# A change to a kernel

A Trainium2 kernel in Tile for eight cores. Each change is traced through the code before it is run; then its result is given, and at the end why.

## The inputs

From the reference program:

~~~python
kernel_name = 'mk_prb_d2_jaxref_r8_179cee'
~~~

The reference program's inputs, by name, type and shape, before any split over the cores:

~~~text
L0_attn_x: bfloat16 [4, 1024, 128]
L0_attn_w_kv_down: bfloat16 [128, 128]
L0_attn_w_kv_up: bfloat16 [128, 2048]
L0_attn_w_q: bfloat16 [128, 1024]
L0_attn_w_out: bfloat16 [1024, 128]
L0_ffn_w_gate: bfloat16 [352, 128]
L0_ffn_w_up: bfloat16 [352, 128]
L0_ffn_w_down: bfloat16 [128, 352]
L1_attn_wq: bfloat16 [128, 128]
L1_attn_bq: bfloat16 [128]
L1_attn_wk: bfloat16 [128, 128]
L1_attn_bk: bfloat16 [128]
L1_attn_wv: bfloat16 [128, 128]
L1_attn_bv: bfloat16 [128]
L1_attn_wo: bfloat16 [128, 128]
L1_attn_bo: bfloat16 [128]
L1_attn_rel_bias: bfloat16 [32, 16]
L1_ffn_W1: bfloat16 [512, 128]
L1_ffn_b1: bfloat16 [512]
L1_ffn_W2: bfloat16 [128, 512]
L1_ffn_b2: bfloat16 [128]
~~~

## The kernel

This version passes the check below. Parts that the changes do not touch are left out, as marked.

~~~python
import numpy as np
from concourse import bass, mybir
from concourse.libnrt import (
    PhysicalAddress,
    get_dma_mask_from_physical,
    logical_to_physical_core_id,
    TRN2_NUM_CORES_PER_NODE as NODE,
)
AF = mybir.ActivationFunctionType
ALU = mybir.AluOpType
AX = mybir.AxisListType
F32, F16, BF, U32, I32 = (mybir.dt.float32, mybir.dt.float16, mybir.dt.bfloat16, mybir.dt.uint32, mybir.dt.int32)
GROUPS = [list(range(8))]
NEG = -1.0e30
S8 = float(np.sqrt(8.0))
# ... lines 16 to 38 left out
def _n_engines(arm, src, dst):
    return bin(get_dma_mask_from_physical(_phys(arm, src), _phys(arm, dst))).count("1")
def _buckets():
    r = np.arange(-127, 257)
    n = r
    nf = np.maximum(n, 1).astype(np.float32)
    large = 16 + (np.log(nf / np.float32(16)) / np.float32(np.log(8.0)) * np.float32(16)).astype(np.int32)
    large = np.minimum(large, 31)
    return np.maximum(np.where(n < 16, n, large), 0)
def kernel(tc, ins, outs):
    nc = tc.nc
    out = outs[0]
    mm = nc.tensor.matmul
    V, A, G = nc.vector, nc.scalar, nc.gpsimd
    import ml_dtypes
    eye = np.eye(128)
    kk, qq = np.meshgrid(np.arange(128), np.arange(128), indexing="ij")
# ... lines 56 to 62 stand in the diff
        for h in range(8):
            sel[64 * p + h, h, :] = 1.0
    c_sel = nc.inline_tensor(sel.astype(np.float16), name="c_sel")
    bk = _buckets()
# ... lines 67 to 78 stand in the diff
    kR[0] = 1.0
    for r in range(3):
        qR[:, 1 + r, : 128 * (r + 1)] = 1.0
# ... lines 82 to 91 stand in the diff
    from contextlib import ExitStack
    with ExitStack() as es:
        cp = es.enter_context(tc.sbuf_pool(name="cp", bufs=1))
        wk2 = es.enter_context(tc.sbuf_pool(name="wk2", bufs=2))
        dr = es.enter_context(tc.tile_pool(name="dr", bufs=1, space=bass.MemoryType.DRAM))
        def T(shape, dt, name, tag=None):
            return cp.tile(shape, dt, name=name, tag=tag or name)
        pid_s = nc.sync.partition_id()
        h_s = pid_s % 2
        pid_v = nc.vector.partition_id()
        h_v = pid_v % 2
        xb = T([128, 8, 128], BF, "xb")
        xsrc = ins["L0_attn_x"][:, :, :].rearrange("b (t p) c -> p (b t) c", p=128)
        nc.sync.dma_start(out=xb[:, 0:4, :], in_=xsrc[:, 0:4, :])
# ... lines 106 to 108 left out
        wkvd = T([128, 128], BF, "wkvd")
        nc.scalar.dma_start(out=wkvd[:], in_=ins["L0_attn_w_kv_down"][:, :])
        wq0 = T([128, 512], BF, "wq0")
        nc.scalar.dma_start(out=wq0[:], in_=ins["L0_attn_w_q"][:, :])
        wkv = T([128, 2, 512], BF, "wkv")
# ... lines 114 to 116 left out
        cbf = T([128, 3, 128], BF, "cbf")
# ... lines 118 to 121 left out
        id32 = T([128, 128], F32, "id32")
        nc.sync.dma_start(out=id32[:], in_=c_f32[:, :])
        wgu = T([88, 4, 128], BF, "wgu")
        nc.sync.dma_start(out=wgu[:, 0:2, :], in_=ins["L0_ffn_w_gate"][:, :].rearrange("(a p) c -> p a c", p=88))
        nc.sync.dma_start(out=wgu[:, 2:4, :], in_=ins["L0_ffn_w_up"][:, :].rearrange("(a p) c -> p a c", p=88))
        wdn = T([128, 176], BF, "wdn")
        nc.sync.dma_start(out=wdn[:], in_=ins["L0_ffn_w_down"][:, :])
        wo0 = T([128, 4, 128], BF, "wo0")
        nc.sync.dma_start(out=wo0[:], in_=ins["L0_attn_w_out"][:, :].rearrange("(c p) n -> p c n", p=128))
        wl1raw = {}
        for nm in ("wq", "wk", "wv", "wo"):
            wl1raw[nm] = T([128, 128], BF, "l1" + nm)
            nc.sync.dma_start(out=wl1raw[nm][:], in_=ins["L1_attn_" + nm][:, :])
        rb = T([32, 16], BF, "rb")
# ... lines 136 to 151 stand in the diff
        nc.sync.dma_start(out=bqk[:, 0, :], in_=ins["L1_attn_bq"][:].unsqueeze(0))
        nc.sync.dma_start(out=bqk[:, 1, :], in_=ins["L1_attn_bk"][:].unsqueeze(0))
        wt1 = T([128, 4, 128], BF, "w1w")
        nc.sync.dma_start(out=wt1[:], in_=ins["L1_ffn_W1"][:, :].rearrange("(c p) n -> p c n", p=128))
        wt2 = T([128, 4, 128], BF, "w2w")
        nc.sync.dma_start(out=wt2[:], in_=ins["L1_ffn_W2"][:, :].rearrange("p (c n) -> p c n", c=4))
        b1 = T([128, 4], BF, "b1")
        bvc = T([128, 1], BF, "bvc")
        bob2 = T([1, 2, 128], BF, "bob2")
        with nc.allow_non_contiguous_dma(reason="bias columns"):
            nc.sync.dma_start(out=b1[:], in_=ins["L1_ffn_b1"][:].rearrange("(c p) -> p c", p=128))
            nc.sync.dma_start(out=bvc[:], in_=ins["L1_attn_bv"][:].unsqueeze(1))
        nc.sync.dma_start(out=bob2[:, 0, :], in_=ins["L1_attn_bo"][:].unsqueeze(0))
        nc.sync.dma_start(out=bob2[:, 1, :], in_=ins["L1_ffn_b2"][:].unsqueeze(0))
        rx = T([128, 8, 128], F16, "rx")
        gat = T([128, 8, 4, 128], BF, "gat")
        V.memset(gat[:], 0.0)
        ones32 = T([128, 128], F32, "ones32")
        G.memset(ones32[:], 1.0)
        mneg = [T([128, 128], F16, f"mneg{i}") for i in range(2)]
        for i in range(2):
            G.memset(mneg[i][:], 0.0)
        v0 = T([128, 8, 8, 65], F16, "v0")
        G.memset(v0[:, :, :, 64:65], 1.0)
        v1 = T([128, 8, 16, 32], F16, "v1")
        V.memset(v1[:], 0.0)
        G.memset(v1[:, :, :, 8:9], 1.0)
        mpad = [T([128, 2, 2, 4, 32], F16, f"mpad{i}") for i in range(2)]
        for i in range(2):
            G.memset(mpad[i][:], 0.0)
        def ln_stats(src, n, nm):
            st = T([128, n, 6], F32, nm + "st")
            mv = T([128, n, 2], F32, nm + "mv")
            for t in range(n):
                V.bn_stats(out=st[:, t, :], in_=src(t))
                V.bn_aggr(out=mv[:, t, :], in_=st[:, t, :])
            v = T([128, n], F32, nm + "v")
            V.tensor_scalar(out=v[:], in0=mv[:, :, 1], scalar1=1e-5, scalar2=None, op0=ALU.add)
            yi = T([128, n], I32, nm + "yi")
            V.tensor_scalar(out=yi[:], in0=v[:].bitcast(I32), scalar1=1, scalar2=None, op0=ALU.arith_shift_right)
            V.tensor_scalar(out=yi[:], in0=yi[:], scalar1=-1.0, scalar2=float(0x5F3759DF), op0=ALU.mult, op1=ALU.add)
            cur = yi[:].bitcast(F32)
            a = T([128, n], F32, nm + "a")
            for it in range(2):
                r = T([128, n], F32, f"{nm}r{it}")
                V.scalar_tensor_tensor(out=a[:], in0=cur, scalar=-0.5, in1=cur, op0=ALU.mult, op1=ALU.mult)
                V.tensor_tensor(out=a[:], in0=a[:], in1=v[:], op=ALU.mult)
                V.scalar_tensor_tensor(out=r[:], in0=a[:], scalar=1.5, in1=cur, op0=ALU.add, op1=ALU.mult)
                cur = r[:]
            return mv, r
        def quant(x3, P, nb, out3, nm):
# ... lines 203 to 205 left out
            def scale():
                am = T([P, nb], F32, nm + "am")
                V.tensor_reduce(out=am[:], in_=x3, axis=AX.X, op=ALU.max, apply_absolute_value=True)
                V.tensor_scalar(out=sc[:], in0=am[:], scalar1=float(np.float32(1.0 / 6.0)), scalar2=1e-12, op0=ALU.mult, op1=ALU.max)
                rc = T([P, nb], F32, nm + "rc")
                V.tensor_scalar(out=rc[:], in0=sc[:], scalar1=1.0 + 2.0**-22, scalar2=None, op0=ALU.mult)
                V.reciprocal(rc[:], rc[:])
                G.tensor_tensor(out=y[:], in0=x3, in1=bc(rc[:]), op=ALU.mult)
            def round_():
                K = wk2.tile([P, nb, 16], F32, tag="qK", name=nm + "K")
                V.tensor_scalar(out=K[:].bitcast(U32), in0=y[:].bitcast(U32), scalar1=EXPMASK, scalar2=None, op0=ALU.bitwise_and)
                V.tensor_scalar(out=K[:], in0=K[:], scalar1=1.0, scalar2=1.5 * 2.0**22, op0=ALU.max, op1=ALU.mult)
                V.tensor_tensor(out=y[:], in0=y[:], in1=K[:], op=ALU.add)
                G.tensor_tensor(out=y[:], in0=y[:], in1=K[:], op=ALU.subtract)
                G.tensor_tensor(out=out3, in0=y[:], in1=bc(sc[:]), op=ALU.mult)
            return scale, round_
        blk = lambda i: slice(128 * i, 128 * i + 128)
        def warm(o):
            n = o.shape[-1]
            mm(o, wq0[:, 0:128], wq0[:, 0:n], start=True, stop=True)
        with tc.collective(replica_groups=GROUPS, shared_outs=[rx[:], gat[:]], sems=5) as cc:
# ... lines 227 to 247 left out
            def norm0(n):
                mv, r = stats[n]
                for t in range(4):
                    V.tensor_scalar(out=xn16[:, 4 * n + t, :], in0=xb[:, 4 * n + t, :], scalar1=mv[:, t, 0:1], scalar2=r[:, t : t + 1], op0=ALU.subtract, op1=ALU.mult)
                for t in range(4):
                    G.tensor_scalar(out=xn[:, 4 * n + t, :], in0=xb[:, 4 * n + t, :], scalar1=mv[:, t, 0:1], scalar2=r[:, t : t + 1], op0=ALU.subtract, op1=ALU.mult)
            half = lambda n: slice(512 * n, 512 * n + 512)
            def front_t(n):
                pt = small("pxT", F16)
                for t in range(4):
                    nc.tensor.transpose(pt[:, blk(t)], xn16[:, 4 * n + t, :], id16[:])
                A.copy(out=xnT[:, half(n)], in_=pt[:, 0:512])
            def front_l(n):
                p = small("plat", tag="po")
                mm(p[:], wkvd[:], xnT[:, half(n)], start=True, stop=True)
                V.tensor_copy(latT[:, half(n)], p[:])
            def front_q(n, c):
                p = big("pq")
                for d in range(2):
                    mm(p[:, half(d)], wq0[:, blk(c + d)], xnT[:, half(n)], start=True, stop=True)
                A.mul(qT[:, c : c + 2, half(n)], p[:].rearrange("p (c n) -> p c n", c=2), 0.125)
            def front_k(n, c, eng):
                p = big("pk")
                for d in range(2):
                    mm(p[:, half(d)], wkv[:, 0, blk(c + d)], latT[:, half(n)], start=True, stop=True)
                (V.tensor_copy if eng is V else A.copy)(out=kT[:, c : c + 2, half(n)], in_=p[:].rearrange("p (c n) -> p c n", c=2))
            def front_v(t, eng):
                p = big("pv")
                for d in range(2):
                    mm(p[:, half(d)], latT[:, blk(t + d)], wkv[:, 1, :], start=True, stop=True)
                (V.tensor_copy if eng is V else A.copy)(out=v0[:, t : t + 2, :, 0:64], in_=p[:].rearrange("p (t h d) -> p t h d", t=2, h=8))
            def rows(par):
                return slice(64 * par, 64 * par + 64)
            def normalise(j, po, par, hs):
                V.reciprocal(rcs[:, j, 4 * par : 4 * par + 4], po[:, :, 64])
                V.tensor_tensor(out=o16s[j][:].rearrange("p a b d -> p (a b) d")[:, hs, :], in0=po[:, :, 0:64], in1=rcs[:, j, 4 * par : 4 * par + 4].unsqueeze(2).to_broadcast([128, 4, 64]), op=ALU.mult)
# ... lines 284 to 295 left out
            def true_max(j):
                mp = wk2.tile([128, 8, 8], F32, tag="mp", name="mp")
                for b in range(j + 1):
                    for par in range(2):
                        bl = true_banks(j, par)[b]
                        tl = big("s")
                        if b == 0:
                            mm(tl[:, 0:512], idbf, mskN.unsqueeze(1).to_broadcast([128, 4, 128]), start=True, stop=False)
                        for n, (h, i) in enumerate(bl):
                            mm(tl[:, blk(n)], qT[rows(par), h // 2, blk(j)], kT[rows(par), h // 2, blk(i)], start=(b > 0 and n == 0), stop=(n == 3))
                        t3 = tl[:, 0:512].rearrange("p (n k) -> p n k", n=4)
                        if b == 0:
                            V.tensor_reduce(out=mp[:, par::2, j], in_=t3, axis=AX.X, op=ALU.max)
                        else:
                            for n, (h, i) in enumerate(bl):
                                V.tensor_reduce(out=mp[:, h, i : i + 1], in_=tl[:, blk(n)], axis=AX.X, op=ALU.max)
# ... lines 312 to 315 left out
            def true_exp(j, mt):
                o16s[j] = wk2.tile([128, 2, 4, 64], F16, tag="o16", name="o16")
                for par in range(2):
# ... lines 319 to 321 left out
                    for b in range(j + 1):
                        bl = true_banks(j, par)[b]
                        tl = big("st")
                        if b == 0:
                            mm(tl[:, 0:512], idbf, mskT.unsqueeze(1).to_broadcast([128, 4, 128]), start=True, stop=False)
                        for n, (h, i) in enumerate(bl):
                            mm(tl[:, blk(n)], kT[rows(par), h // 2, blk(i)], qT[rows(par), h // 2, blk(j)], start=(b > 0 and n == 0), stop=False)
                        for n, (h, i) in enumerate(bl):
                            mm(tl[:, blk(n)], csel[rows(par), h, :], mt[rows(par), :], start=False, stop=(n == 3))
                        pu = wk2.tile([128, 512], BF, tag="put", bufs=8, name="put")
                        A.activation(pu[:], tl[:, 0:512], AF.Exp)
                        for n in range(4):
                            pus[bl[n]] = pu[:, blk(n)]
                    for c in range(4):
                        h = 2 * c + par
                        for i in range(j + 1):
                            mm(po3[:, c, :], pus[(h, i)], v0[:, i, h, :], start=(i == 0), stop=(i == j))
                    normalise(j, po3, par, slice(par, 8, 2))
                transpose_o(j)
            def transpose_o(j):
                p = small("poT", F16)
                for c in range(4):
                    nc.tensor.transpose(p[:, blk(c)], o16s[j][:, c // 2, 2 * (c % 2) : 2 * (c % 2) + 2, :].rearrange("p a b -> p (a b)") , id16[:])
# ... lines 345 to 347 left out
            def unit(j, c):
                w = 128 * (j + 1)
                tl = [big("st") for _ in range(2)]
                warm(tl[0][:, 0:512])
                for i in range(j + 1):
                    for par in range(2):
                        mm(tl[par][:, blk(i)], kT[rows(par), c, blk(i)], qT[rows(par), c, blk(j)], start=(i % 4 == 0), stop=(i % 4 == 3 or i == j))
                pu = pp0.tile([128, 2, w], BF, tag="pu", name="pu")
                for par in range(2):
                    h = 2 * c + par
                    A.activation(pu[:, par, :], tl[par][:, 0:w], AF.Exp, bias=nb[:, h : h + 1])
                G.affine_select(out=pu[:, :, 128 * j : w], in_=pu[:, :, 128 * j : w], pattern=[[0, 2], [1, 128]], compare_op=ALU.is_ge, fill=0.0, base=0, channel_multiplier=-1)
                pend.append((j, c, pu))
            def drain(n=0):
                while len(pend) > n:
                    j, c, pu = pend.pop(0)
# ... lines 364 to 368 left out
                    for par in range(2):
                        h = 2 * c + par
                        for i in range(j + 1):
                            mm(po3[:, 2 * (c % 2) + par, :], pu[:, par, blk(i)], v0[:, i, h, :], start=(i == 0), stop=(i == j))
                    if c % 2:
                        a = c // 2
                        normalise(j, po3, a, slice(4 * a, 4 * a + 4))
                    if c == 3:
                        late.append(j)
            late = []
            def attend(*todo):
                for j, c, *work in todo:
# ... lines 381 to 384 left out
                    if late and late[0] < j and c:
                        transpose_o(late.pop(0))
            def finish0(j):
                pf = small("pf")
                for c in range(4):
                    mm(pf[:, 0:128], oT[:, j, blk(c)], wo0[:, c, :], start=(c == 0), stop=False)
                for a in range(2):
                    mm(pf[:, 0:128], hqT[:, a, blk(j)], wdT[:, a, :], start=False, stop=(a == 1))
                V.tensor_copy(tx[:, j, :], pf[:, 0:128])
                G.tensor_tensor(out=xs[:, j, :], in0=xb[:, j, :], in1=tx[:, j, :], op=ALU.add)
# ... lines 395 to 405 left out
            def ffn_wdt():
                p = small("pwd", F16)
                for a in range(2):
                    nc.tensor.transpose(p[0:88, blk(a)], wdq[:, 88 * a : 88 * a + 88], id16[:])
# ... lines 410 to 416 left out
            def ffn_xt(n):
                xqT = fx["xqT", n] = wk2.tile([128, 512], F32, tag="xqT", bufs=1, name="xqT")
                p = small("pxq")
                for t in range(4):
                    nc.tensor.transpose(p[:, blk(t)], fx["xq", n][:, t, :], id32[:])
                V.tensor_copy(xqT[:], p[:])
                fx["hid", n] = wk2.tile([128, 4, 176], F32, tag="hid", bufs=1, name="hid")
            def ffn_gu(n, t):
# ... lines 425 to 427 left out
                for d in range(2):
                    mm(p3[:, d, 0:352], xqT[:, blk(t + d)], wguT[:], start=True, stop=True)
                th = wk2.tile([128, 2, 176], F32, tag="th", name="th")
                A.activation(th[:], p3[:, :, 0:176], AF.Tanh, scale=0.5)
                sg = wk2.tile([128, 2, 176], F32, tag="sg", name="sg")
                V.scalar_tensor_tensor(out=sg[:], in0=th[:], scalar=1.0, in1=p3[:, :, 0:176], op0=ALU.add, op1=ALU.mult)
                V.scalar_tensor_tensor(out=hid[:, t : t + 2, :], in0=sg[:], scalar=0.5, in1=p3[:, :, 176:352], op0=ALU.mult, op1=ALU.mult)
            def ffn_h(n):
                hq = fx["hq", n] = wk2.tile([128, 4, 176], F16, tag="hq", bufs=1, name="hq")
                fx["qh", n] = quant(fx["hid", n][:].rearrange("p a (n s) -> p (a n) s", s=16), 128, 44, hq[:].rearrange("p a (n s) -> p (a n) s", s=16), f"qh{n}")
                fx["qh", n][0]()
            def ffn_ht(n, a):
                p = small("phq", F16)
                for t in range(4):
# ... lines 442 to 448 stand in the diff
            def l1_weight(nm):
                p = small("pw" + nm, BF)
# ... lines 451 to 465 stand in the diff
                vec = T([16, 384], F16, "vec")
                V.tensor_copy(vec[:], p[0:16, 0:384])
                vd = dr.tile([16, 384], F16, name="vd")
                nc.sync.dma_start(out=vd[:], in_=vec[:])
# ... lines 470 to 484 stand in the diff
                def codes():
                    s1 = T([128, 1], F32, nm + "s1")
                    V.tensor_reduce(out=s1[:], in_=w[:].rearrange("p a b -> p (a b)"), axis=AX.X, op=ALU.add, apply_absolute_value=True)
                    p = small("pt" + nm)
                    mm(p[:, 0:1], ones32[:], s1[:], start=True, stop=True)
                    th = T([128, 2], F32, nm + "th")
                    V.tensor_scalar(out=th[:, 0:1], in0=p[:, 0:1], scalar1=1.0 / 65536.0, scalar2=1e-8, op0=ALU.mult, op1=ALU.max)
                    V.tensor_scalar(out=th[:, 0:1], in0=th[:, 0:1], scalar1=0.5, scalar2=None, op0=ALU.mult)
                    V.tensor_scalar(out=th[:, 1:2], in0=th[:, 0:1], scalar1=-1.0, scalar2=None, op0=ALU.mult)
                    V.tensor_scalar(out=a[:], in0=w[:], scalar1=th[:, 0:1], scalar2=None, op0=ALU.is_gt)
                    V.scalar_tensor_tensor(out=a[:], in0=w[:], scalar=th[:, 1:2], in1=a[:], op0=ALU.is_lt, op1=ALU.subtract)
                def turn():
                    p = small("pu" + nm, BF)
                    for c in range(4):
                        nc.tensor.transpose(p[:, blk(c)], a[:, c, :], idbf)
                    wts[nm] = T([128, 4, 128], BF, nm + "t")
                    V.tensor_scalar(out=wts[nm][:].rearrange("p a b -> p (a b)"), in0=p[:, 0:512], scalar1=-1.0, scalar2=None, op0=ALU.mult)
# ... lines 502 to 504 left out
            def l1_consts():
                b1f = wts["b1f"] = T([128, 4], F32, "b1f")
                G.tensor_copy(b1f[:], b1[:])
                p = small("pcr")
                mm(p[0:1, 0:128], bvc[:], wl1["wo"][:], start=True, stop=True)
                crow = wts["crow"] = T([1, 128], F32, "crow")
                V.tensor_tensor(out=crow[:], in0=p[0:1, 0:128], in1=bob2[:, 0, :], op=ALU.add)
                V.tensor_tensor(out=crow[:], in0=crow[:], in1=bob2[:, 1, :], op=ALU.add)
            nb = T([128, 8], F32, "nb")
            run = lambda f, *a: (lambda: f(*a))
            with order():
# ... lines 516 to 524 left out
                front_k(0, 2, A)
                mg0 = true_max(0)
                front_v(0, A)
# ... lines 528 to 534 left out
                V.tensor_scalar(out=dg[:], in0=id32[0:8, 0:8], scalar1=cmin[:, 0:1], scalar2=None, op0=ALU.mult)
                front_t(1)
                p = small("pcb")
                mm(p[:, 0:8], ones32[0:8, :], dg[:], start=True, stop=True)
                V.tensor_scalar(out=nb[:], in0=p[:, 0:8], scalar1=SHIFT, scalar2=None, op0=ALU.add)
                front_v(2, V)
                true_exp(0, mt0)
                attend(
# ... lines 543 to 553 left out
                    (3, 3, run(front_v, 6, A)),
# ... lines 555 to 566 left out
                    (7, 0, lambda: fx["qh", 1][1](), run(l1_weight, "wo"), tern1[0]),
# ... lines 568 to 576 left out
            w1t, w2t, b1f, crow = wts["w1"], wts["w2"], wts["b1f"], wts["crow"]
# ... lines 578 to 582 left out
            V.scalar_tensor_tensor(out=bad[:], in0=ext[:, 1:2], scalar=RC_LO, in1=bad[:], op0=ALU.is_lt, op1=ALU.add)
            p = small("pbad")
            mm(p[0:1, 0:1], bad[:], ones32[:, 0:1], start=True, stop=True)
# ... lines 586 to 596 left out
            ps1 = es.enter_context(tc.psum_pool(name="ps1", bufs=1, reuse_waits="tile"))
            pp1 = es.enter_context(tc.sbuf_pool(name="pp1", bufs=13))
            def big1(name="d", dt=F32):
                return ps1.tile([128, 1024 if dt == F32 else 2048], dt, tag="d", bufs=3, name=name)
            def misc(name, dt=F32):
                return ps1.tile([128, 512 if dt == F32 else 1024], dt, tag="m", bufs=1, name=name)
            x1 = T([128, 8, 128], F32, "x1", "x32")
            xm16 = T([128, 8, 128], F16, "xm16", "x16")
            xmT = T([128, 1024], F16, "xmT", "xT")
            q1 = T([128, 2, 4, 512], F16, "q1", "qT")
            k1 = T([128, 4, 1024], F16, "k1", "kT")
            g1 = T([128, 4, 512], BF, "g1")
            qaug = {}
            def ln1():
                mv, r = ln_stats(lambda t: x1[:, t, :], 8, "ln1")
                nmr = T([128, 8], F32, "nmr")
                V.scalar_tensor_tensor(out=nmr[:], in0=mv[:, :, 0], scalar=-1.0, in1=r[:], op0=ALU.mult, op1=ALU.mult)
                for t in range(4):
                    V.tensor_scalar(out=xm16[:, t, :], in0=x1[:, t, :], scalar1=mv[:, t, 0:1], scalar2=r[:, t : t + 1], op0=ALU.subtract, op1=ALU.mult)
                    A.activation(xm16[:, 4 + t, :], x1[:, 4 + t, :], AF.Identity, scale=r[:, 4 + t : 5 + t], bias=nmr[:, 4 + t : 5 + t])
                for n in range(2):
                    pt = (misc if n else big1)("pxmT", F16)
# ... lines 619 to 642 stand in the diff
                    mm(p[:, 512 * d : 512 * d + 512], w1t[:, c + d, :], xmT[:, 0:512], start=True, stop=True)
                for d in range(2):
                    A.activation(g1[:, c + d, :], p[:, 512 * d : 512 * d + 512], AF.Gelu, bias=b1f[:, c + d : c + d + 1])
            def values1():
                p = big1("pv1")
                for t in range(8):
                    mm(p[:, blk(t)], xmT[:, blk(t)], wl1["wv"][:], start=(t % 4 == 0), stop=(t % 4 == 3))
                A.copy(out=v1[:, :, :, 0:8], in_=p[:].rearrange("p (t h d) -> p t h d", t=8, h=16))
            def rw(i):
# ... lines 652 to 659 stand in the diff
            mps, pts, po1, o16s1 = {}, {}, {}, {}
            def maxes(d):
                s_, tt, v, n = d
                tp, g = steps[s_]
                t = 2 * tp + tt
                if (tt, v, n) == (0, 0, 0):
                    mps[s_] = wk2.tile([128, 2, 4, 2], F32, tag="mp1", name="mp1")
                tl = big1()
                bd = {t: "d", (t - 1) % 8: "s"}
                hit = [k for k in bd if k // 4 == n]
                def scores():
# ... lines 671 to 681 stand in the diff
                V.tensor_reduce(out=mpad[s_ % 2][:, v, :, v::2, 8], in_=mps[s_][:, :, v::2, :], axis=AX.X, op=ALU.max, negate=True)
            def augment(s_, v):
                tp, g = steps[s_]
                p = misc("pma")
                mm(p[:, 0:256], id16[:], q1[:, v, g, 256 * tp : 256 * tp + 256], start=True, stop=False)
                for tt in range(2):
                    mm(p[:, blk(tt)], mpad[s_ % 2][:, v, tt].rearrange("p a b -> p (a b)"), id16[:], start=False, stop=(tt == 1))
                qa = qaug[s_, v] = wk2.tile([128, 256], F16, tag="qa", bufs=4, name="qa")
                A.copy(out=qa[:], in_=p[:, 0:256])
            def exps(a):
                s_, kk, v = a
                tp, g = steps[s_]
                t0 = 2 * tp
# ... lines 695 to 733 stand in the diff
                o = po1[s_ // 2][:, 256 * (s_ % 2) : 256 * (s_ % 2) + 256]
                oTs[s_] = wk2.tile([128, 256], BF, tag="oTs", name="oTs")
                A.copy(out=oTs[s_][:], in_=o)
            def out_b(s_):
                tp, g = steps[s_]
                if g == 0:
                    o16s1[tp] = wk2.tile([128, 2, 16, 8], F16, tag="o161", name="o161")
# ... lines 741 to 768 stand in the diff
                    cc.remote_dma(gat[:, rank, 2 * tp : 2 * tp + 2, :], y[:].rearrange("p (a b) -> p a b", a=2), remote_sem=cc.sems[1 + tp], **_route(arm, 0))
                    if rank == 0:
                        cc.wait_inc(cc.sems[1 + tp], sum(_n_engines(arm, r, 0) for r in range(8)), acquire=[gat[:]])
                for tt in range(2):
                    (nc.sync, nc.scalar)[tt].dma_start(
                        out=out[:, :, :].rearrange("b (h t p) c -> p (b h) t c", h=2, p=128)[:, :, 2 * tp + tt, :],
                        in_=gat[:, :, 2 * tp + tt, :],
                    )
            LEAD = 7
            with order():
                w = big1("warm")
                for n in range(26):
                    warm(w[:, 0:512])
# ... lines 782 to 806 stand in the diff
                        work.append(exps(alist[n]))
                    if d < len(dlist):
                        work.append(maxes(dlist[d]))
                    for sc, _ in work:
                        sc()
                    for _, bn in work:
# ... lines 813 to 834 stand in the diff
~~~

## The check

Each version is built for the chip and then run in the instruction-level simulator with its race detector on. The run must end, and the outputs must be finite and agree with the reference within bounds. A version can fail by a data race, a semaphore race, a deadlock, NaN or inf, wrong values, a read of memory that it has not written, or a refusal by the build. The simulator fills memory that was never written with NaN and refuses most reads of bytes that still belong to an earlier tile. Tile gives a tile its slot at its first write; tiles of one tag take their slots in the order in which the code first writes them, while other ready work may be reordered; a deadlock over slots is found when the kernel is built.

## Change 1, to the kernel above

~~~diff
--- before.py
+++ after.py
@@ -56,7 +56,8 @@
     mT = np.where(kk > qq, NEG, 0.0)
     c_f32 = nc.inline_tensor(eye.astype(np.float32), name="c_eye32")
     c_f16 = nc.inline_tensor(eye.astype(np.float16), name="c_eye16")
-    c_flip = nc.inline_tensor(eye[::-1].astype(np.float16), name="c_flip")
+    fl = eye[::-1]
+    c_flip = nc.inline_tensor(np.concatenate([fl, np.roll(fl, 64, 0)], 1).astype(np.float16), name="c_flip")
     c_bf = nc.inline_tensor(np.concatenate([eye, mT, mT.T], 1).astype(ml_dtypes.bfloat16), name="c_bf")
     sel = np.zeros((128, 8, 128))
     for p in range(2):
@@ -67,12 +68,11 @@
     oh = (np.arange(32)[:, None] == bk[None, :]).astype(np.float32)
     oh[31, :] -= 1.0
     c_oh = nc.inline_tensor(oh.astype(ml_dtypes.bfloat16), name="c_oh")
-    qL = np.zeros((5, 2, 4, 4, 32))
+    qL = np.zeros((5, 4, 4, 32))
     kL = np.zeros((5, 4, 4, 32))
     kL[0, :, :, 8] = 1.0
     for r in range(4):
-        for v in range(2):
-            qL[1 + r, v, :, v::2, 9 + r] = S8
+        qL[1 + r, :, :, 9 + r] = S8
     qR = np.zeros((2, 5, 512))
     kR = np.zeros((5, 1024))
     qR[:, 0] = 1.0
@@ -82,10 +82,14 @@
         kR[1 + r, 128 * (r + 1) : 128 * (r + 2)] = 1.0
     qR[0, 4] = 1.0
     kR[4, 512:] = 1.0
-    c_qL = nc.inline_tensor(qL.reshape(5, 1024).astype(np.float16), name="c_qL")
+    c_qL = nc.inline_tensor(qL.reshape(5, 512).astype(np.float16), name="c_qL")
     c_kL = nc.inline_tensor(kL.reshape(5, 512).astype(np.float16), name="c_kL")
     c_qR = nc.inline_tensor(qR.reshape(10, 512).astype(np.float16), name="c_qR")
     c_kR = nc.inline_tensor(kR.astype(np.float16), name="c_kR")
+    vm = np.zeros((128, 2), np.float32)
+    for v in range(2):
+        vm[(np.arange(128) // 32) % 2 == v, v] = 1.0 / S8
+    c_vm = nc.inline_tensor(vm, name="c_vm")
     hf = np.zeros((2, 128, 1), np.float32)
     hf[1] = 1.0
     c_hf = nc.inline_tensor(hf.reshape(256, 1), name="c_hf")
@@ -136,16 +140,18 @@
         nc.sync.dma_start(out=rb[:], in_=ins["L1_attn_rel_bias"][:, :])
         coh = T([32, 384], BF, "coh")
         nc.sync.dma_start(out=coh[:], in_=c_oh[:, :])
-        flip = T([128, 128], F16, "flip")
-        nc.sync.dma_start(out=flip[:], in_=c_flip[:, :])
+        flip = T([128, 2, 128], F16, "flip")
+        nc.sync.dma_start(out=flip[:].rearrange("p a b -> p (a b)"), in_=c_flip[:, :])
         hfl = T([128, 1], F32, "hfl")
         nc.sync.dma_start(out=hfl[:], in_=c_hf[bass.ds(h_s * 128, 128), :])
-        qLt = T([5, 2, 4, 4, 32], F16, "qLt")
+        qLt = T([5, 4, 4, 32], F16, "qLt")
+        vmask = T([128, 2], F32, "vmask")
+        nc.sync.dma_start(out=vmask[:], in_=c_vm[:, :])
         kLt = T([5, 4, 4, 32], F16, "kLt")
         qRt = T([5, 512], F16, "qRt")
         kRt = T([5, 1024], F16, "kRt")
         bqk = T([1, 2, 128], BF, "bqk")
-        nc.sync.dma_start(out=qLt[:].rearrange("r v a b c -> r (v a b c)"), in_=c_qL[:, :])
+        nc.sync.dma_start(out=qLt[:].rearrange("r a b c -> r (a b c)"), in_=c_qL[:, :])
         nc.sync.dma_start(out=kLt[:].rearrange("r a b c -> r (a b c)"), in_=c_kL[:, :])
         nc.sync.dma_start(out=qRt[:], in_=c_qR[bass.ds(h_s * 5, 5), :])
         nc.sync.dma_start(out=kRt[:], in_=c_kR[:, :])
@@ -442,7 +448,7 @@
                     nc.tensor.transpose(p[0:88, blk(t)], fx["hq", n][:, t, 88 * a : 88 * a + 88], id16[:])
                 V.tensor_copy(hqT[:, a, 512 * n : 512 * n + 512], p[0:88, 0:512])
             wl1 = {}
-            twq = T([128, 2, 4, 4, 32], BF, "twq")
+            twq = T([128, 4, 4, 32], BF, "twq")
             twk = T([128, 4, 4, 32], BF, "twk")
             G.memset(twq[:], 0.0)
             G.memset(twk[:], 0.0)
@@ -451,15 +457,14 @@
                 nc.tensor.transpose(p[:, 0:128], wl1raw[nm][:], idbf)
                 p4 = p[:, 0:128].rearrange("p (g i d) -> p g i d", g=4, i=4)
                 if nm == "wq":
-                    for v in range(2):
-                        V.tensor_copy(twq[:, v, :, v::2, 0:8], p4[:, :, v::2, :])
+                    V.tensor_copy(twq[:, :, :, 0:8], p4)
                 elif nm == "wk":
                     V.tensor_copy(twk[:, :, :, 0:8], p4)
                 else:
                     wl1[nm] = T([128, 128], BF, "t" + nm)
                     V.tensor_copy(wl1[nm][:], p[:, 0:128])
-            tab = T([128, 16, 2, 128], F16, "tab")
-            tabx = T([128, 16, 128], F16, "tabx")
+            tab = T([128, 2, 16, 2, 128], F16, "tab")
+            tabx = T([128, 2, 16, 128], F16, "tabx")
             def l1_tables():
                 p = small("pvec")
                 mm(p[0:16, 0:384], rb[:], coh[:], start=True, stop=True)
@@ -470,15 +475,17 @@
                 with nc.allow_non_contiguous_dma(reason="Toeplitz"):
                     for b_, x0 in ((0, 0), (1, 128)):
                         src = bass.AP(tensor=vd[:].tensor, offset=vd[:].offset + x0, ap=[[1, 128], [384, 16], [1, 128]])
-                        nc.sync.dma_start(out=tab[:, :, b_, :], in_=src)
+                        nc.sync.dma_start(out=tab[:, 0, :, b_, :], in_=src)
+                    for a in range(2):
+                        nc.sync.dma_start(out=tab[64 * a : 64 * a + 64, 1], in_=tab[64 - 64 * a : 128 - 64 * a, 0])
                     for r in range(4):
                         nc.sync.dma_start(
                             out=kLt[1 + r : 2 + r, :, :, 9 + r : 10 + r].rearrange("r g i o -> r (g i) o"),
                             in_=vd[:, 0:1].unsqueeze(0),
                         )
-                G.tensor_scalar(out=tabx[:], in0=tab[:, :, 1, :], scalar1=hfl[:, 0:1], scalar2=1.0, op0=ALU.mult, op1=ALU.mult)
-                for v in range(2):
-                    G.tensor_copy(qLt[0:1, v, :, v::2, 0:8], bqk[:, 0, :].rearrange("r (g i d) -> r g i d", g=4, i=4)[:, :, v::2, :])
+                for a in range(2):
+                    G.tensor_scalar(out=tabx[:, a], in0=tab[:, a, :, 1, :], scalar1=hfl[:, 0:1], scalar2=1.0, op0=ALU.mult, op1=ALU.mult)
+                G.tensor_copy(qLt[0:1, :, :, 0:8], bqk[:, 0, :].rearrange("r (g i d) -> r g i d", g=4, i=4))
                 G.tensor_copy(kLt[0:1, :, :, 0:8], bqk[:, 1, :].rearrange("r (g i d) -> r g i d", g=4, i=4))
             def ternary(w, nm):
                 a = T([128, 4, 128], BF, nm + "a")
@@ -619,24 +626,18 @@
                     for t in range(4):
                         nc.tensor.transpose(pt[:, blk(t)], xm16[:, 4 * n + t, :], id16[:])
                     (A.copy if n else V.tensor_copy)(out=xmT[:, 512 * n : 512 * n + 512], in_=pt[:, 0:512])
-            def proj_q(g):
-                p = big1("pq1")
+            def proj_q(g, where=None):
+                p = where or misc("pq1")
+                mm(p[:, 0:512], twq[:, g].rearrange("p a b -> p (a b)"), xmT[:, 0:512], start=True, stop=False)
+                mm(p[:, 0:512], qLt[:, g].rearrange("p a b -> p (a b)"), qRt[:], start=False, stop=True)
                 for v in range(2):
-                    o = p[:, 512 * v : 512 * v + 512]
-                    mm(o, twq[:, v, g].rearrange("p a b -> p (a b)"), xmT[:, 0:512], start=True, stop=False)
-                    mm(o, qLt[:, v, g].rearrange("p a b -> p (a b)"), qRt[:], start=False, stop=True)
-                A.mul(q1[:, :, g, :], p[:].rearrange("p (v n) -> p v n", v=2), 1.0 / S8)
-            def proj_k(g):
-                p = big1("pk1")
-                for n in range(2):
-                    s = slice(512 * n, 512 * n + 512)
-                    mm(p[:, s], twk[:, g].rearrange("p a b -> p (a b)"), xmT[:, s], start=True, stop=False)
-                    mm(p[:, s], kLt[:, g].rearrange("p a b -> p (a b)"), kRt[:, s], start=False, stop=True)
-                if g == 0:
-                    A.copy(out=k1[:, g, 0:512], in_=p[:, 0:512])
-                    V.tensor_copy(k1[:, g, 512:1024], p[:, 512:1024])
-                else:
-                    A.copy(out=k1[:, g, :], in_=p[:])
+                    A.activation(q1[:, v, g, :], p[:, 0:512], AF.Copy, scale=vmask[:, v : v + 1])
+            def proj_k(g, n, where=None, eng=A):
+                p = where or misc("pk1")
+                s = slice(512 * n, 512 * n + 512)
+                mm(p[:, 0:512], twk[:, g].rearrange("p a b -> p (a b)"), xmT[:, s], start=True, stop=False)
+                mm(p[:, 0:512], kLt[:, g].rearrange("p a b -> p (a b)"), kRt[:, s], start=False, stop=True)
+                (A.copy if eng is A else V.tensor_copy)(out=k1[:, g, s], in_=p[:, 0:512])
             def ffn1(c):
                 p = big1("ph1")
                 for d in range(2):
@@ -652,8 +653,8 @@
                 return slice(32 * i, 32 * i + 32)
             def rw2(u):
                 return slice(64 * u, 64 * u + 64)
-            def sub(t, h):
-                return tab[:, h, 1, :] if t else tabx[:, h, :]
+            def sub(t, r, x, h):
+                return tab[r, x, h, 1, :] if t else tabx[r, x, h, :]
             steps = [(tp, g) for tp in range(2) for g in range(4)]
             dlist = [(s_, tt, v, n) for s_ in range(8) for v in range(2) for tt in range(2) for n in range(2)]
             alist = [(s_, kk, v) for s_ in range(8) for v in range(2) for kk in range(4)]
@@ -671,11 +672,15 @@
                     for u in range(2):
                         mm(tl[:, 512 * u : 512 * u + 512], q1[rw2(u), v, g, blk(t)], k1[rw2(u), g, 512 * n : 512 * n + 512], start=True, stop=(not hit))
                 def band():
-                    for u in range(2):
-                        h = 4 * g + 2 * u + v
-                        for m, k in enumerate(hit):
-                            tb = tab[:, h, 0, :] if bd[k] == "d" else sub(t, h)
-                            mm(tl[:, 512 * u + 128 * (k % 4) : 512 * u + 128 * (k % 4) + 128], tb, flip[:], start=False, stop=(m == len(hit) - 1))
+                    for m, k in enumerate(hit):
+                        for x in range(2):
+                            for u in range(2):
+                                h = 4 * g + 2 * u + v
+                                r = rw2(u)
+                                tb = tab[r, x, h, 0, :] if bd[k] == "d" else sub(t, r, x, h)
+                                c = 64 * (x == u)
+                                o = 512 * u + 128 * (k % 4) + c
+                                mm(tl[:, o : o + 64], tb, flip[r, x, c : c + 64], start=False, stop=(x == 1 and m == len(hit) - 1))
                     V.tensor_reduce(out=mps[s_][:, tt, v::2, n], in_=tl[:].rearrange("p (u k) -> p u k", u=2), axis=AX.X, op=ALU.max)
                 return scores, band
             def augment_max(s_, v):
@@ -695,39 +700,39 @@
                 qa = qaug[s_, v]
                 tl = big1()
                 todo = []
-                for u in range(2):
-                    h = 4 * g + 2 * u + v
-                    for e in range(2):
-                        k = 2 * kk + e
-                        o = tl[:, 512 * u + 256 * e : 512 * u + 256 * e + 256]
-                        if k == t0:
-                            todo.append((u, o, flip[:], tab[:, h].rearrange("p a b -> p (a b)")))
-                        elif k == t0 + 1:
-                            todo.append((u, o[:, 128:256], flip[:], tab[:, h, 0, :]))
-                        elif k == (t0 - 1) % 8:
-                            todo.append((u, o[:, 0:128], flip[:], sub(t0, h)))
+                for e in range(2):
+                    k = 2 * kk + e
+                    if k == t0:
+                        todo.append((256 * e, 256 * e + 256, lambda r, x, h: tab[r, x, h].rearrange("p a b -> p (a b)")))
+                    elif k == t0 + 1:
+                        todo.append((256 * e + 128, 256 * e + 256, lambda r, x, h: tab[r, x, h, 0, :]))
+                    elif k == (t0 - 1) % 8:
+                        todo.append((256 * e, 256 * e + 128, lambda r, x, h: sub(t0, r, x, h)))
                 def scores():
                     for e in range(2):
                         k = 2 * kk + e
                         for u in range(2):
                             mm(tl[:, 512 * u + 256 * e : 512 * u + 256 * e + 256], k1[rw2(u), g, blk(k)], qa[rw2(u), :], start=(e == 0), stop=(e == 1 and not todo))
                 def band():
-                    for n, (u, o, l, r_) in enumerate(todo):
-                        mm(o, l, r_, start=False, stop=all(x[0] != u for x in todo[n + 1 :]))
+                    for n, (a0, a1, f) in enumerate(todo):
+                        for x in range(2):
+                            for u in range(2):
+                                r = rw2(u)
+                                mm(tl[:, 512 * u + a0 : 512 * u + a1], flip[r, x, :], f(r, x, 4 * g + 2 * u + v), start=False, stop=(x == 1 and n == len(todo) - 1))
                     pu = pp1.tile([128, 1024], BF, tag="pu1", name="pu1")
                     A.activation(pu[:], tl[:], AF.Exp)
                     for u in range(2):
                         for e in range(2):
                             pts[s_, 2 * u + v, 2 * kk + e] = pu[:, 512 * u + 256 * e : 512 * u + 256 * e + 256]
                 return scores, band
-            def values(s_, kk):
+            def values(s_, kk, heads=range(4)):
                 g = steps[s_][1]
-                if s_ % 2 == 0 and kk == 0:
+                if s_ % 2 == 0 and kk == 0 and s_ // 2 not in po1:
                     po1[s_ // 2] = ps1.tile([128, 512], F32, tag="o", bufs=1, name="po1")
                 o = po1[s_ // 2][:, 256 * (s_ % 2) : 256 * (s_ % 2) + 256]
                 for e in range(2):
                     k = 2 * kk + e
-                    for i in range(4):
+                    for i in heads:
                         mm(o[rw(i), :], v1[:, k, 4 * g + i, :], pts.pop((s_, i, k)), start=(k == 0), stop=(k == 7), tile_position=(0, 32 * i))
             oTs = {}
             def out_a(s_):
@@ -741,28 +746,38 @@
                 p = misc("poT1", BF)
                 for tt in range(2):
                     nc.tensor.transpose(p[:, blk(tt)], oTs[s_][:, blk(tt)], idbf)
+                yield
                 p4 = p[:, 0:256].rearrange("p (t i d) -> p t i d", t=2, i=4)
                 rc = wk2.tile([128, 2, 4], F32, tag="rc1", name="rc1")
                 V.reciprocal(rc[:], p4[:, :, :, 8])
                 V.tensor_tensor(out=o16s1[tp][:, :, 4 * g : 4 * g + 4, :], in0=p4[:, :, :, 0:8], in1=rc[:].unsqueeze(3).to_broadcast([128, 2, 4, 8]), op=ALU.mult)
-            def fin1(tp):
+                yield
+            ys = {}
+            def fin1(tp, deep=False):
                 o16 = o16s1.pop(tp)
+                pf = big1("pf1") if deep else None
+                if deep:
+                    fin_ffn(tp, pf)
                 p = misc("poT2", F16)
                 for tt in range(2):
                     nc.tensor.transpose(p[:, blk(tt)], o16[:, tt].rearrange("p a b -> p (a b)"), id16[:])
                 oT1 = wk2.tile([128, 256], F16, tag="oT1", name="oT1")
                 A.copy(out=oT1[:], in_=p[:, 0:256])
-                pf = misc("pf1")
+                yield
+                if not deep:
+                    pf = misc("pf1")
+                    fin_ffn(tp, pf)
                 for tt in range(2):
-                    t = 2 * tp + tt
-                    o = pf[:, blk(tt)]
+                    mm(pf[:, blk(tt)], oT1[:, blk(tt)], wl1["wo"][:], start=False, stop=(tt == 1))
+                yield
+                ys[tp] = T([128, 256], BF, f"y{tp}")
+                V.tensor_tensor(out=ys[tp][:], in0=pf[:, 0:256], in1=x1[:, 2 * tp : 2 * tp + 2, :].rearrange("p a b -> p (a b)"), op=ALU.add)
+                yield
+            def fin_ffn(tp, pf):
+                for tt in range(2):
                     for c in range(4):
-                        mm(o, g1[:, c, blk(t)], w2t[:, c, :], start=(c == 0), stop=False)
-                    mm(o, ones32[0:1, :], crow[:], start=False, stop=False)
-                    mm(o, oT1[:, blk(tt)], wl1["wo"][:], start=False, stop=True)
-                y = T([128, 256], BF, f"y{tp}")
-                V.tensor_tensor(out=y[:], in0=pf[:, 0:256], in1=x1[:, 2 * tp : 2 * tp + 2, :].rearrange("p a b -> p (a b)"), op=ALU.add)
-                return y
+                        mm(pf[:, blk(tt)], g1[:, c, blk(2 * tp + tt)], w2t[:, c, :], start=(tt + c == 0), stop=False)
+                    mm(pf[:, blk(tt)], ones32[0:1, :], crow[:], start=False, stop=False)
             def send(tp, y):
                 for arm in tc.SwitchCoreId([mybir.EngineType.Pool], n=4 * NODE):
                     rank = arm.logical % 8
@@ -782,25 +797,51 @@
                 V.tensor_tensor(out=x1[:, 0:4, :], in0=xs[:, bass.ds(h_v * 4, 4), :], in1=rx[:, bass.ds(h_v * 4, 4), :], op=ALU.add)
                 V.tensor_tensor(out=x1[:, 4:8, :], in0=xs[:, bass.ds(4 - h_v * 4, 4), :], in1=rx[:, bass.ds(4 - h_v * 4, 4), :], op=ALU.add)
                 ln1()
-                proj_q(0)
-                proj_k(0)
+                p = big1("pqk")
+                proj_q(0, p[:, 0:512])
+                proj_k(0, 0, p[:, 512:1024], V)
+                proj_k(0, 1, eng=V)
                 def after_max(d):
                     if d % 4 == 3:
                         augment_max(d // 8, (d // 4) % 2)
-                def lead(d):
+                def both_k(g):
+                    p = big1("pk1")
+                    for n in range(2):
+                        proj_k(g, n, p[:, half(n)])
+                fill = {0: [lambda: ffn1(0)], 1: [lambda: ffn1(2)], 3: [lambda: proj_q(1, big1("pq1"))], 5: [lambda: both_k(1)]}
+                for d in range(LEAD):
                     sc, bn = maxes(dlist[d])
                     sc()
                     bn()
                     after_max(d)
-                    if d >= 2 and (d - 2) % 4 == 3:
-                        augment((d - 2) // 8, ((d - 2) // 4) % 2)
-                fill = [lambda: ffn1(0), lambda: ffn1(2), values1, lambda: proj_q(1), lambda: proj_k(1), lambda: proj_q(2), lambda: proj_k(2), lambda: proj_q(3), lambda: proj_k(3)]
-                for d in range(LEAD):
-                    lead(d)
-                    if fill:
-                        fill.pop(0)()
-                ys = {}
-                for n in range(len(alist) + 8):
+                    if d == 5:
+                        augment(0, 0)
+                    for f in fill.get(d, ()):
+                        f()
+                slots = {n: [] for n in range(72)}
+                put = lambda n, f, *a: slots[n].append(lambda: f(*a))
+                put(0, values1)
+                for g, n0 in ((2, 1), (3, 9)):
+                    put(n0, proj_k, g, 0)
+                    put(n0 + 2, proj_k, g, 1)
+                    put(n0 + 4, proj_q, g)
+                for h in range(1, 16):
+                    put(4 * h + 5 - LEAD, augment, h // 2, h % 2)
+                for s_ in range(7):
+                    for kk in range(4):
+                        put(8 * s_ + 6 + (2 - s_ // 6) * kk, values, s_, kk)
+                    put(8 * s_ + (12 if s_ < 6 else 10), out_a, s_)
+                    ob = out_b(s_)
+                    put(8 * s_ + (16 if s_ < 6 else 11), next, ob)
+                    put(8 * s_ + (17 if s_ < 6 else 12), next, ob)
+                fin = []
+                put(43, lambda: fin.append(fin1(0)))
+                for n in (43, 44, 45):
+                    put(n, lambda: next(fin[0]))
+                for kk in range(4):
+                    put(58 + kk, values, 7, kk, (0, 2))
+                    put(62 + kk - kk // 3, values, 7, kk, (1, 3))
+                for n in range(len(slots)):
                     work = []
                     d = n + LEAD
                     if n < len(alist):
@@ -813,22 +854,12 @@
                         bn()
                     if d < len(dlist):
                         after_max(d)
-                    m = d - 2
-                    if m % 4 == 3 and m < len(dlist):
-                        augment(m // 8, (m // 4) % 2)
-                    if n == 1:
-                        for f in fill:
-                            f()
-                    for s_ in range(8):
-                        last = s_ == 7
-                        for kk in range(4):
-                            if n == 8 * s_ + (6 + kk if last else 7 + 2 * kk):
-                                values(s_, kk)
-                        if n == 8 * s_ + (9 if last else 13):
-                            out_a(s_)
-                        if n == 8 * s_ + (9 if last else 15):
-                            out_b(s_)
-                            if steps[s_][1] == 3:
-                                ys[steps[s_][0]] = fin1(steps[s_][0])
+                    for f in slots[n]:
+                        f()
+                out_a(7)
+                for _ in out_b(7):
+                    pass
+                for _ in fin1(1, True):
+                    pass
             for tp in range(2):
                 send(tp, ys[tp])
~~~

### Trace

1. The diff, in order.
 - `c_flip` becomes [128, 256]: `fl` beside `np.roll(fl, 64, 0)`.
 - `qL`, `qLt` and `twq` lose the v axis; `c_vm`/`vmask` [128, 2] is new.
 - `tab` is [128, 2, 16, 2, 128] and `tabx` [128, 2, 16, 128]. Two SBUF-to-SBUF DMAs fill `tab[:, 1]`.
 - `proj_q` and `proj_k` take an optional PSUM area, else tag "m" (one bank, bufs=1); q is masked on ScalarE.
 - `sub` and both `band` functions use K=64 row halves.
 - `values` gets `heads`; `out_b` and `fin1` become generators; `fin_ffn` is split off.
 - The schedule becomes `slots` 0..71.

2. Does the swapped copy hold the right halves? For a=0 `tab[0:64, 1]` takes `tab[64:128, 0]`; for a=1 `tab[64:128, 1]` takes `tab[0:64, 0]`. Row p of copy 1 is therefore row (p+64)%128, and `np.roll(fl, 64, 0)` row p is `fl` row (p+64)%128. For each u, x=0 and x=1 together cover all 128 contraction rows once. The DMAs read what the Toeplitz DMAs wrote into the same tile, and Tile tracks that read-after-write. Partitions are in dim 0 only, as the Trainium skill's SBUF page demands. The bytes agree.

3. Does `c = 64 * (x == u)` pick the nonzero columns? `fl[p, c]` is 1 where p+c=127. With u=0, x=0, rows 0..63 reach columns 64..127, so c=64. With u=0, x=1, source rows 64..127 reach 0..63, so c=0. With u=1, x=0, rows 64..127 give c=0; x=1 gives c=64. Every column of the 128 block gets exactly one band term, added over the scores (`start=False`). The final `stop` falls at x=1 on the last m, once per u.

4. In `exps` the stationary operand is `flip[r, x, :]` [64, 128], and the moving one is [64, 256] or [64, 128]. For t0=0, kk=0: k=0 gives columns 0:256 (diagonal, then sub), k=1 gives 128:256. For kk=3, k=7 is (t0-1)%8, e=1, columns 256:384 with `sub(0, ...)`, which is `tabx`. These are the old ranges, and the lambdas bind no loop variable.

5. Might different row tiles now write one PSUM bank? The PSUM page reports a collision there. Here u=0 writes `tl[:, 0:512]` and u=1 `tl[:, 512:1024]`, two separate banks. Rows `rw2(u)` belong to scores and band alike, so one bank sees one row half only.

6. Masked projection. Output partition is 32i+d, and `vm` sets 1/S8 where (p//32)%2 == v, which is i%2 == v, the heads that `v::2` filled before. The matmul covers M=128, so both reads take written data and the rest become zero. Bias row 0 and rows 9+r of `qLt` are now filled for every i and masked likewise. The operand is F32 [128, 1], a per-partition scale the ScalarE page allows on an ACTIVATE. Its DMA load precedes use.

7. Tag "d" is 3×2 banks, "m" 1, "o" 1: eight banks as before. `big1("pqk")` gives q bank 0 and k bank 1; each opens with its own `start=True`.

8. Are projections ready before use? g=1: q at d=3, k at d=5, first use d=8. g=2: slots 1, 3, 5, with d=16 at n=9. g=3: slots 9, 11, 13, with d=24 at n=17. `values1` in slot 0 precedes `values(0, 0)` in slot 6. All come first.

9. Augmentation. `augment(0, 0)` follows d=5, after its max at d=3. Half h goes to slot 4h-2, and its `exps` starts at n=4h: h=1 in slot 2 for n=4, h=15 in slot 58 for n=60. Its `augment_max` is at d=4h+3, so n=4h-4. The chain is ordered.

10. `values(s, kk)` needs tiles 8s+kk and 8s+4+kk. For s<6 it is at 8s+6+2kk: s=0, kk=3 in slot 12, tiles 3 and 7. For s=6 slots are 54..57, tiles up to 55. For s=7 heads (0, 2) run in 58..61 with tiles 56..59, and heads (1, 3) in 62, 63, 64, 64 with tiles 60..63. The dictionary keys exist each time. Could 13 `pu1` slots run out? Tile 3 is released in slot 12, while tile 13 is the first one that would need a reused slot; at n=12 seven are live. There is room.

11. Does a `start` in `values` break an open group? Heads use quadrants 32i, independent by the PSUM page. The even step ends at 8s+12 before the odd one starts at 8s+14; s=6 ends at 57 and s=7 starts at 58. Splitting s=7 by heads keeps quadrants apart. `po1` is replaced at 8s+6, after `out_a(s-1)` at 8s+4. For s=6 that is 54 after 52.

12. Could a yield hold the single "m" bank while another writer comes first? `out_b` holds `poT1` from 8s+16 to 8s+17 (59 to 60 for s=6). Augments are in slots ≡2 mod 4, projections end at 13, and `fin1(0)` holds `pf1` from 44 to 45, between augments at 42 and 46. The first next in 43 follows the append there, and `out_b(3)` is done at 41. No "m" user falls between, so no slot cycle arises.

13. `fin_ffn` starts only at tt+c=0, which clears the whole bank's bits; tt=1's first matmul finds them clear and overwrites. The `wo` matmuls then add, with stop at tt=1. In the deep call `pf` is a "d" tile while `poT2` takes "m", so both live without conflict. The final loops run both generators to the end, so `ys[1]` exists before `send`; `ys[0]` comes from slot 45.

14. Space: `tab` +8192, `tabx` +4096, `flip` +256, `qLt` and `twq` -1024 each, a small `vmask`: roughly 10.5 KB per partition. The total cannot be formed, as several tiles are in omitted lines; nothing printed points to the limit. `order()` is omitted too.

15. No fault was found. The riskiest new access is the K=64 band over the swapped table, closed by `c = 64 * (x == u)` with the roll; next is the held "m" bank, closed by slots 4h-2 against 8s+16/17. The forecast is that this version will pass, with residual doubt on space and on `AF.Copy` with an AP scale at the builder.

Verdict before the run: it passes the check (chance of passing: 83 in 100).

### Result

The version passed the check.

## Why change 1 passed

A near version deadlocked:

~~~text
concourse.bass_interp.DeadlockException: Deadlock detected!
Tile pf1_5431 (needed by I-5432, InstMatmult from kernel.py::773) is waiting for a slot of tag 'm' of pool 'ps1' (bufs=1); all of that tag's slots are held by poT1_5420.
If the tiles on a line above must be live at the same time, raise bufs= for their tag or give some of them another tag.
Core 0, ins I-5433, InstMatmult from kernel.py::773 deadlocked waiting for instruction I-5432, InstMatmult from kernel.py::773 to start in instruction I-5433
Core 0, ins I-5434, InstMatmult from kernel.py::773 deadlocked waiting for instruction I-5433, InstMatmult from kernel.py::773 to start in instruction I-5434
[cut]
~~~

From that version to this one (the hunks that bear on the fault; 8 others are left out):

~~~diff
--- before.py
+++ after.py
@@ -673,7 +677,9 @@
                             for u in range(2):
                                 h = 4 * g + 2 * u + v
-                                tb = tab[:, h, 0, :] if bd[k] == "d" else sub(t, h)
-                                r = rw2(x ^ u)
-                                mm(tl[:, 512 * u + 128 * (k % 4) : 512 * u + 128 * (k % 4) + 128], tb[r], flip[r, :], start=False, stop=(x == 1 and m == len(hit) - 1))
+                                r = rw2(u)
+                                tb = tab[r, x, h, 0, :] if bd[k] == "d" else sub(t, r, x, h)
+                                c = 64 * (x == u)
+                                o = 512 * u + 128 * (k % 4) + c
+                                mm(tl[:, o : o + 64], tb, flip[r, x, c : c + 64], start=False, stop=(x == 1 and m == len(hit) - 1))
                     V.tensor_reduce(out=mps[s_][:, tt, v::2, n], in_=tl[:].rearrange("p (u k) -> p u k", u=2), axis=AX.X, op=ALU.max)
                 return scores, band
@@ -709,9 +715,9 @@
                             mm(tl[:, 512 * u + 256 * e : 512 * u + 256 * e + 256], k1[rw2(u), g, blk(k)], qa[rw2(u), :], start=(e == 0), stop=(e == 1 and not todo))
                 def band():
-                    for n, (a0, a1, l, r_) in enumerate(todo):
+                    for n, (a0, a1, f) in enumerate(todo):
                         for x in range(2):
                             for u in range(2):
-                                r = rw2(x ^ u)
-                                mm(tl[:, 512 * u + a0 : 512 * u + a1], l[r], r_(4 * g + 2 * u + v)[r], start=False, stop=(x == 1 and n == len(todo) - 1))
+                                r = rw2(u)
+                                mm(tl[:, 512 * u + a0 : 512 * u + a1], flip[r, x, :], f(r, x, 4 * g + 2 * u + v), start=False, stop=(x == 1 and n == len(todo) - 1))
                     pu = pp1.tile([128, 1024], BF, tag="pu1", name="pu1")
                     A.activation(pu[:], tl[:], AF.Exp)
@@ -824,16 +830,16 @@
                 for s_ in range(7):
                     for kk in range(4):
-                        put(8 * s_ + 6 + 2 * kk, values, s_, kk)
-                    put(8 * s_ + 12, out_a, s_)
+                        put(8 * s_ + 6 + (2 - s_ // 6) * kk, values, s_, kk)
+                    put(8 * s_ + (12 if s_ < 6 else 10), out_a, s_)
                     ob = out_b(s_)
-                    put(8 * s_ + 16, next, ob)
-                    put(8 * s_ + 17, next, ob)
+                    put(8 * s_ + (16 if s_ < 6 else 11), next, ob)
+                    put(8 * s_ + (17 if s_ < 6 else 12), next, ob)
                 fin = []
-                put(44, lambda: fin.append(fin1(0)))
-                for n in (44, 48, 49):
+                put(43, lambda: fin.append(fin1(0)))
+                for n in (43, 44, 45):
                     put(n, lambda: next(fin[0]))
                 for kk in range(4):
                     put(58 + kk, values, 7, kk, (0, 2))
-                    put(62 + kk - (kk == 3), values, 7, kk, (1, 3))
+                    put(62 + kk - kk // 3, values, 7, kk, (1, 3))
                 for n in range(len(slots)):
                     work = []
~~~

The riskiest place is tag "m" of `ps1`, which has `bufs=1`, now that generators write its one bank in one slot and read it in a later one.

In the near version `put(8 * s_ + 16, next, ob)` for s_=4 ran in slot 48 and wrote `poT1`; its readers, `V.reciprocal` and the multiply, came in slot 49. `for n in (44, 48, 49)` put the second `next(fin[0])` in slot 48 too, behind it, so `fin_ffn` wrote `pf1` while `poT1` still awaited its readers. The message says this: `pf1_5431` waits for "m", held by `poT1_5420`. By the given rule, tiles of one tag are first written in code order. The likely closure is that the release sat behind the blocked matmuls in the `order()` block, whose body is not printed.

Now `for n in (43, 44, 45)` writes `pf1` in 44 and reads it in 45. `poT1` is held 40–41 and 48–49, and augments fall in 42 and 46.

Two more near-version hazards are gone (both not run). `rw2(x ^ u)` put two row tiles into one PSUM bank, which the PSUM page forbids at the same time; `rw2(u)` does not. Step 7 opened at slot 58 while step 6 added until 60, and its `start` would clear step 6's bits; step 6 now ends at 57.

On a chip. No chip run of this version is shown, and a pass in the simulator leaves that open.

The trace in hindsight. The forecast was right. Step 12 decided it: it named the held "m" bank and the free gap from 42 to 46, which the near version did not use for `pf1`. Steps 5 and 11 closed the row-tile and open-group risks by sound recounts.

Step 4 has a false count: "k=1 gives 128:256". There e=1, so `256 * e + 128, 256 * e + 256` is 384:512; 128:256 holds only inside that 256-column block. The conclusion that the ranges are unchanged still stands.

Step 6 misnames "rows 9+r of `qLt`": the tile has five rows, and `qL[1 + r, :, :, 9 + r] = S8` fills rows 1+r at inner column 9+r. The masking argument holds, since that column lands on output partition 32i+9+r.

The result settles the doubts left in step 15: the space fits, and the build takes `AF.Copy` with a per-partition scale. Step 14's total rested on left-out lines, and the ordering behind step 12 on the unprinted `order()`.

To carry over. When a helper on a one-buffer PSUM tag is split into generators, list for each schedule slot which tile of that tag is written and which slot holds its last read, and check that no other tile of the tag is first written in between, call order inside a slot included.
